# A change to a kernel

A Trainium2 kernel in Tile for eight cores. Each change is traced through the code before it is run; then its result is given, and at the end why.

## The inputs

From the reference program:

~~~python
kernel_name = 'mk_prb_d1_jaxref_r8_f38f38'
_drawn_inputs = setup_float32
def setup_float32(seed: int=0):
    np.random.seed(seed)
    _w = jnp.asarray
    def _L0_attn_setup():
        import jax, jax.numpy as jnp
        import numpy as np
        B, L, D, H = (4, 512, 256, 16)
        HD = D // H
        EPS = 1e-09
        def phi(x):
            return jax.nn.elu(x) + 1.0
        key = jax.random.key(0)
        k1, k2, k3 = jax.random.split(key, 3)
        x = jax.random.normal(k1, (B, L, D), dtype=jnp.float32)
        W_qkv = jax.random.normal(k2, (3 * D, D), dtype=jnp.float32) * D ** (-0.5)
        W_out = jax.random.normal(k3, (D, D), dtype=jnp.float32) * D ** (-0.5)
        return {'x': x, 'W_qkv': W_qkv, 'W_out': W_out}
    _L0_attn_in = _L0_attn_setup()
    def _L0_ffn_setup():
        import jax, jax.numpy as jnp
        import numpy as np
        HID = 256
        E = 8
        TOP_K = 2
        F = 176
        FS = 352
        SCALE = 2.5
        key = jax.random.key(0)
        ks = jax.random.split(key, 8)
        s = 0.02
        return {'hidden_states': jax.random.normal(ks[0], (1, 256, HID), jnp.float32), 'w_router': jax.random.normal(ks[1], (HID, E), jnp.float32) * s, 'w_gate': jax.random.normal(ks[2], (E, HID, F), jnp.float32) * s, 'w_up': jax.random.normal(ks[3], (E, HID, F), jnp.float32) * s, 'w_down': jax.random.normal(ks[4], (E, F, HID), jnp.float32) * s, 'ws_gate': jax.random.normal(ks[5], (HID, FS), jnp.float32) * s, 'ws_up': jax.random.normal(ks[6], (HID, FS), jnp.float32) * s, 'ws_down': jax.random.normal(ks[7], (FS, HID), jnp.float32) * s}
    _L0_ffn_in = _L0_ffn_setup()
    _d = {'L0_attn_x': _L0_attn_in['x'], 'L0_attn_W_qkv': _L0_attn_in['W_qkv'], 'L0_attn_W_out': _L0_attn_in['W_out'], 'L0_ffn_w_router': _L0_ffn_in['w_router'], 'L0_ffn_w_gate': _L0_ffn_in['w_gate'], 'L0_ffn_w_up': _L0_ffn_in['w_up'], 'L0_ffn_w_down': _L0_ffn_in['w_down'], 'L0_ffn_ws_gate': _L0_ffn_in['ws_gate'], 'L0_ffn_ws_up': _L0_ffn_in['ws_up'], 'L0_ffn_ws_down': _L0_ffn_in['ws_down']}
    _x0 = _d['L0_attn_x']
    _d['L0_attn_x'] = jax.random.normal(jax.random.fold_in(jax.random.key(0), 1), (4, 512, 256), dtype=_x0.dtype)
    del _x0
    return _d
def setup_float32(seed=0):
    import zlib
    import numpy as np
    out = dict(_drawn_inputs(seed))
    spreads = {}
    factors = {'L0_ffn_ws_gate': 2.882,
     'L0_ffn_ws_up': 2.852,
     'L0_ffn_ws_down': 2.846,
     'L0_ffn_w_router': 8.432}
    for name, (base, spread) in spreads.items():
        noise = np.random.default_rng([zlib.crc32(name.encode()), seed]).standard_normal(out[name].shape)
        drawn = base * np.exp(spread * noise) if base else spread * noise
        out[name] = jnp.asarray(drawn.astype(out[name].dtype))
    for name, factor in factors.items():
        out[name] = (out[name] * factor).astype(out[name].dtype)
    return out
def setup_inputs():
    return {k: jnp.asarray(v).astype(jnp.bfloat16) for k, v in setup_float32(0).items()}
~~~

## The kernel

This version passes the check below.

~~~python
import concourse.bass as bass
import concourse.tile as tile
from concourse import mybir
from concourse.libnrt import (
    PhysicalAddress,
    get_dma_mask_from_physical,
    logical_to_physical_core_id,
)
from concourse.masks import make_identity
BF = mybir.dt.bfloat16
F32 = mybir.dt.float32
ACT = mybir.ActivationFunctionType
ALU = mybir.AluOpType
GROUPS = [list(range(8))]
ORDER = """
plr wqT k lg lc123 q kE g2 mx qE km lc4 g8 kf ex T1 v qm max ks qf dn us minea kv s8 g6 s2 rec mr gs rr s6 kvs
ss cexp g4 mineb cbx hs pc gu s4 wdg cb u11 wdl ss2 sg11 g10 hs2 g0 sg01 carry s10 num D0hs sg12 s0 u00 T2
sg10 u01 sg02 den u12 sg00 u02 h01 u10 Ln h02 pw Exp D0h1 h00 woT D0h2 ao0 ao1 D0h0 h10 D0ao h12 D1hs F0 D1ao
D1h0 h11 D1h2 D1h1 F1
"""
BANK = {
    "xt0": 7, "xt1": 6, "wvt": 5, "wkt": 4, "xr": 3, "pwm": 2, "wqt": 0, "plr": 1, "k": 2, "q": 3, "g2": 4,
    "g8": 5, "v": 6, "ks": 7, "us": 1, "g6": 0, "gs": 2, "kvs": 3, "g4": 5, "pc": 6, "gu": 4, "u11": 0, "g10":
    2, "g0": 1, "acc0": 5, "u00": 6, "u01": 4, "u12": 2, "u02": 1, "u10": 3, "pw": 7, "acc1": 4,
}
ON_POOL = {"00", "02", "12", "ao1"}
def input_shard_spec():
    every_core = ("core_a", "core_b", "hbm")
    return {
        "L0_attn_x": (("core_a", "core_b"), "hbm", None),
        "L0_ffn_w_gate": (every_core, None, None),
        "L0_ffn_w_up": (every_core, None, None),
    }
def kernel(tc: tile.TileContext, ins: dict, outs: list) -> None:
    nc = tc.nc
    x_d = ins["L0_attn_x"]
    out_d = outs[0]
    P, T, D = 128, 256, 256
    E, F, FS = 8, 176, 352
    NJ = E * F // P
    with (
        tc.sbuf_pool(name="const", bufs=1) as cp,
        tc.sbuf_pool(name="work", bufs=1) as wp,
        tc.psum_pool(name="banks", bufs=1) as pp,
        tc.manual_schedule(),
    ):
        def sb(name, shape, dt=F32):
            return wp.tile(shape, dt, name=name)
        ps_tiles = {}
        def psum(name, shape, dt=F32):
            if name not in ps_tiles:
                ps_tiles[name] = pp.tile(shape, dt, name="p_" + name, tag=f"bank{BANK[name]}")
            return ps_tiles[name]
        x_sb = sb("x_sb", [P, 2, D], BF)
        wk_sb = sb("wk_sb", [P, 2, D], BF)
        wv_sb = sb("wv_sb", [P, 2, D], BF)
        wq_sb = sb("wq_sb", [P, 2, D], BF)
        wo_sb = sb("wo_sb", [P, 2, D], BF)
        wr_sb = sb("wr_sb", [P, 2, E], BF)
        wsg_sb = sb("wsg_sb", [P, 2, FS], BF)
        wsu_sb = sb("wsu_sb", [P, 2, FS], BF)
        wsd_sb = sb("wsd_sb", [P, 3, D], BF)
        wg_sb = sb("wg_sb", [P, 2, E, F], BF)
        wu_sb = sb("wu_sb", [P, 2, E, F], BF)
        wd_sb = sb("wd_sb", [P, NJ, D], BF)
        wg1_sb = sb("wg1_sb", [P, 2, F], BF)
        wu1_sb = sb("wu1_sb", [P, 2, F], BF)
        dma = nc.sync.dma_start
        wqkv_v = ins["L0_attn_W_qkv"][:, :].rearrange("(o p) d -> p o d", p=P)
        dma(out=x_sb[:], in_=x_d[:, :, :].rearrange("b (t p) d -> p (b t) d", p=P))
        nc.scalar.dma_start(out=wk_sb[:], in_=wqkv_v[:, 2:4, :])
        nc.scalar.dma_start(out=wv_sb[:], in_=wqkv_v[:, 4:6, :])
        dma(out=wg1_sb[:], in_=ins["L0_ffn_w_gate"][:, :, :].rearrange("e (p k) f -> p (e k) f", k=2))
        dma(out=wq_sb[:], in_=wqkv_v[:, 0:2, :])
        dma(out=wu1_sb[:], in_=ins["L0_ffn_w_up"][:, :, :].rearrange("e (p k) f -> p (e k) f", k=2))
        dma(out=wr_sb[:], in_=ins["L0_ffn_w_router"][:, :].rearrange("(p k) e -> p k e", k=2))
        dma(out=wo_sb[:], in_=ins["L0_attn_W_out"][:, :].rearrange("(o p) d -> p o d", p=P))
        dma(out=wsg_sb[:], in_=ins["L0_ffn_ws_gate"][:, :].rearrange("(p k) f -> p k f", k=2))
        dma(out=wsu_sb[:], in_=ins["L0_ffn_ws_up"][:, :].rearrange("(p k) f -> p k f", k=2))
        nc.scalar.preload_act_table_set("natural_log_exp_and_others")
        warm = sb("warm", [P, 512], BF)
        nc.vector.memset(warm[:], 0.0)
        ident = sb("ident", [P, P], BF)
        make_identity(nc, ident[:])
        ones = sb("ones", [P, P], BF)
        nc.gpsimd.memset(ones[:], 1.0)
        upper = sb("upper", [P, T], BF)
        nc.gpsimd.memset(upper[:], 1.0)
        nc.gpsimd.affine_select(
            upper[:], upper[:], pattern=[[1, T]], compare_op=ALU.is_ge, fill=0.0, base=0, channel_multiplier=-1
        )
        eps9 = sb("eps9", [P, 1])
        nc.vector.memset(eps9[:], 1e-9)
        eps5 = sb("eps5", [P, 1])
        nc.vector.memset(eps5[:], 1e-5)
        every = sb("every", [P, 9, 4])
        nc.gpsimd.memset(every[:, 0, :], 0.0)
        pieces = ((0, 0, D), (1, 0, D))
        stage = [sb(f"stage{n}", [P, d1 - d0], BF) for n, (t, d0, d1) in enumerate(pieces)]
        gath = [sb(f"gath{t}", [P, 8, D], BF) for t in range(2)]
        cc_cm = tc.collective(
            replica_groups=GROUPS,
            shared_outs=[every[:, 1:9, :], gath[0][:], gath[1][:], wg_sb[:], wu_sb[:]],
            sems=10,
        )
        cc = cc_cm.__enter__()
        pwm = psum("pwm", [P, 512])
        for _ in range(4):
            nc.tensor.matmul(pwm[:], warm[:, 0:P], warm[:], start=True, stop=True)
        def fill():
            nc.tensor.matmul(pwm[:, 0:T], warm[:, 0:P], warm[:, 0:T], start=True, stop=True)
        fill()
        for n, (dst, src) in enumerate(((wg_sb, wg1_sb), (wu_sb, wu1_sb))):
            inc = cc.remote_dma_broadcast_einops(
                dst[:], src[:], remote_sem=cc.sems[n], repeat="R p k f -> S p k R f"
            )
            cc.wait_inc(cc.sems[n], inc, acquire=[dst[:]])
        dma(out=wsd_sb[:, 0:2, :], in_=ins["L0_ffn_ws_down"][0:256, :].rearrange("(o p) d -> p o d", p=P))
        dma(out=wsd_sb[0:96, 2, :], in_=ins["L0_ffn_ws_down"][256:352, :])
        def wtrans(w, name):
            pt = psum(name, [P, 2, 2, P], BF)
            for k in range(2):
                for o in range(2):
                    nc.tensor.transpose(pt[:, k, o, :], w[:, o, k::2], ident[:])
            return pt
        xn = sb("xn", [P, 2, D], BF)
        xrT = sb("xrT", [P, 2, T], BF)
        xT = sb("xT", [P, 2, T], BF)
        wkT = sb("wkT", [P, 2, 2, P], BF)
        wvT = sb("wvT", [P, 2, 2, P], BF)
        wqT = sb("wqT", [P, 2, 2, P], BF)
        st = sb("st", [P, 2, 6])
        mv = sb("mv", [P, 2, 2])
        rstd = sb("rstd", [P, 2])
        pxr = psum("xr", [P, 2, T], BF)
        for t in range(2):
            for k in range(2):
                nc.tensor.transpose(pxr[:, k, t * P : (t + 1) * P], x_sb[:, t, k::2], ident[:])
        for t in range(2):
            nc.vector.bn_stats(st[:, t, :], x_sb[:, t, :])
        for t in range(2):
            nc.vector.bn_aggr(mv[:, t, :], st[:, t, :])
        nc.scalar.activation(rstd[:], mv[:, :, 1], ACT.Ln, bias=eps5[:])
        nc.scalar.activation(rstd[:], rstd[:], ACT.Exp, scale=-0.5)
        nc.scalar.copy(xrT[:], pxr[:])
        pk = wtrans(wk_sb, "wkt")
        pv = wtrans(wv_sb, "wvt")
        nc.scalar.copy(wvT[:], pv[:])
        fill()
        for t in range(2):
            nc.vector.tensor_scalar(
                xn[:, t, :], x_sb[:, t, :], mv[:, t, 0:1], rstd[:, t : t + 1], op0=ALU.subtract, op1=ALU.mult
            )
            px = psum(f"xt{t}", [P, 2, P], BF)
            for k in range(2):
                nc.tensor.transpose(px[:, k, :], xn[:, t, k::2], ident[:])
        nc.vector.tensor_copy(wkT[:], pk[:])
        for t in range(2):
            nc.vector.tensor_copy(xT[:, :, t * P : (t + 1) * P], ps_tiles[f"xt{t}"][:])
        wtrans(wq_sb, "wqt")
        ke, kr, qe, qr = (sb(n, [P, 2, D], BF) for n in ("ke", "kr", "qe", "qr"))
        kf = sb("kf", [P, 2, D], BF)
        kv = sb("kv", [P, 2, D], BF)
        qf = sb("qf", [P, 2, T])
        mine = sb("mine", [P, 4])
        carry = sb("carry", [P, 4])
        lg = sb("lg", [P, 3, E])
        lc = sb("lc", [P, 2, E])
        mx = sb("mx", [P, 2])
        ex = sb("ex", [P, 2, E])
        m8 = sb("m8", [P, 2, 8])
        dn = sb("dn", [P, 2])
        rr = sb("rr", [P, 2, E])
        cexp = sb("cexp", [P, 2, E, 16], BF)
        cb = sb("cb", [P, T], BF)
        ss = sb("ss", [P, 3, T], BF)
        hs = sb("hs", [P, 3, T], BF)
        s = sb("s", [P, NJ, T], BF)
        sg = sb("sg", [P, NJ, T], BF)
        h = sb("h", [P, NJ, T], BF)
        den = sb("den", [P, 2, T])
        num = sb("num", [P, 2, T])
        rden = sb("rden", [P, 2, T])
        ao = sb("ao", [P, 2, T], BF)
        woT = sb("woT", [P, 2, D], BF)
        pid = nc.gpsimd.partition_id()
        idx = nc.gpsimd.snap((pid % 2) * pid)
        wgv = wg_sb[:].rearrange("p k e (q j) -> p k (e q) j", j=NJ)
        wuv = wu_sb[:].rearrange("p k e (q j) -> p k (e q) j", j=NJ)
        tok = [slice(0, P), slice(P, T)]
        wide = lambda ap: ap.unsqueeze(2).to_broadcast([P, 2, E])
        groups = ((0, 4), (4, 8), (8, 11))
        steps = {}
        def step(f):
            steps[f.__name__[3:]] = f
            return f
        def mm(out, lhsT, rhs, first, last):
            nc.tensor.matmul(out, lhsT, rhs, start=first, stop=last)
        @step
        def do_plr():
            p = psum("plr", [P, 3, E])
            for t in range(2):
                for k in range(2):
                    mm(p[:, t, :], xrT[:, k, tok[t]], wr_sb[:, k, :], k == 0, k == 1)
            for k in range(2):
                mm(p[:, 2, :], ones[:], wr_sb[:, k, :], k == 0, k == 1)
        @step
        def do_wqT():
            nc.vector.tensor_copy(wqT[:], ps_tiles["wqt"][:])
        def proj_t(name, wT):
            p = psum(name, [P, 2, D])
            for t in range(2):
                for k in range(2):
                    mm(p[:, t, :], xT[:, k, tok[t]], wT[:, k, :, :].rearrange("p a b -> p (a b)"), k == 0, k == 1)
        @step
        def do_k():
            proj_t("k", wkT)
        @step
        def do_v():
            proj_t("v", wvT)
        @step
        def do_q():
            p = psum("q", [P, 2, T])
            for i in range(2):
                for k in range(2):
                    mm(p[:, i, :], wqT[:, k, i, :], xT[:, k, :], k == 0, k == 1)
        @step
        def do_kE():
            nc.scalar.activation(ke[:], ps_tiles["k"][:], ACT.Exp)
        @step
        def do_qE():
            nc.scalar.activation(qe[:], ps_tiles["q"][:], ACT.Exp)
        @step
        def do_km():
            nc.vector.tensor_scalar(kr[:], ke[:], 1.0, None, op0=ALU.min)
        @step
        def do_qm():
            nc.vector.tensor_scalar(qr[:], qe[:], 1.0, None, op0=ALU.min)
        @step
        def do_kf():
            nc.vector.scalar_tensor_tensor(kf[:], ps_tiles["k"][:], 1.0, kr[:], op0=ALU.add, op1=ALU.max)
        @step
        def do_qf():
            nc.vector.scalar_tensor_tensor(qf[:], ps_tiles["q"][:], 1.0, qr[:], op0=ALU.add, op1=ALU.max)
        @step
        def do_kv():
            nc.vector.tensor_tensor(kv[:], ps_tiles["v"][:], kf[:], op=ALU.mult)
        def running(name, src):
            p = psum(name, [P, 2, T])
            for i in range(2):
                f = slice(i * P, (i + 1) * P)
                mm(p[:, i, 0:P], src[:, 0, f], upper[:, 0:P], True, True)
                mm(p[:, i, P:T], src[:, 0, f], upper[:, P:T], True, False)
                mm(p[:, i, P:T], src[:, 1, f], upper[:, 0:P], False, True)
        @step
        def do_ks():
            running("ks", kf)
        @step
        def do_kvs():
            running("kvs", kv)
        @step
        def do_minea():
            nc.vector.tensor_copy(mine[:, 0:2], ps_tiles["ks"][:, :, T - 1])
        @step
        def do_mineb():
            nc.vector.tensor_copy(mine[:, 2:4], ps_tiles["kvs"][:, :, T - 1])
        @step
        def do_wdg():
            nc.vector.memset(wd_sb[0:1, 0, 0:1], 0.0)
        @step
        def do_wdl():
            nc.sync.dma_start(
                out=wd_sb[:], in_=ins["L0_ffn_w_down"][:, :, :].flatten_outer_dims().rearrange("(p j) d -> p j d", j=NJ)
            )
        @step
        def do_cbx():
            inc = cc.remote_dma_broadcast_einops(
                every[:, 1:9, :], mine[:], remote_sem=cc.sems[2], repeat="R p f -> S p R f"
            )
            cc.wait_inc(cc.sems[2], inc, acquire=[every[:, 1:9, :]])
        @step
        def do_carry():
            nc.gpsimd.tensor_copy(carry[:], every[:, bass.ds(idx, 1), :].rearrange("p a f -> p (a f)"))
        @step
        def do_lg():
            nc.scalar.copy(lg[:], ps_tiles["plr"][:])
        @step
        def do_lc123():
            nc.gpsimd.tensor_tensor(
                lc[:], lg[:, 2:3, :].to_broadcast([P, 2, E]), wide(mv[:, :, 0]), op=ALU.mult
            )
            nc.gpsimd.tensor_tensor(lc[:], lg[:, 0:2, :], lc[:], op=ALU.subtract)
            nc.gpsimd.tensor_tensor(lc[:], lc[:], wide(rstd[:]), op=ALU.mult)
        @step
        def do_mx():
            nc.vector.tensor_reduce(mx[:], lc[:], axis=mybir.AxisListType.X, op=ALU.max)
        @step
        def do_lc4():
            nc.gpsimd.tensor_tensor(lc[:], lc[:], wide(mx[:]), op=ALU.subtract)
        @step
        def do_ex():
            nc.scalar.activation(ex[:], lc[:], ACT.Exp)
        @step
        def do_max():
            for t in range(2):
                nc.vector.max(m8[:, t, :], ex[:, t, :])
        @step
        def do_dn():
            nc.gpsimd.tensor_tensor(dn[:], m8[:, :, 0], m8[:, :, 1], op=ALU.add)
            nc.gpsimd.tensor_scalar(dn[:], dn[:], 0.4, None, op0=ALU.mult)
            nc.gpsimd.memset(m8[:, :, 2:8], -1.0)
        @step
        def do_mr():
            for t in range(2):
                nc.vector.match_replace(rr[:, t, :], m8[:, t, :], ex[:, t, :], 0.0)
        @step
        def do_rec():
            nc.vector.reciprocal(dn[:], dn[:])
        @step
        def do_rr():
            nc.gpsimd.tensor_tensor(rr[:], ex[:], rr[:], op=ALU.subtract)
            nc.gpsimd.tensor_tensor(rr[:], rr[:], wide(dn[:]), op=ALU.mult)
        @step
        def do_cexp():
            nc.gpsimd.tensor_copy(cexp[:], rr[:].unsqueeze(3).to_broadcast([P, 2, E, 16]))
        @step
        def do_pc():
            p = psum("pc", [P, T], BF)
            for t in range(2):
                nc.tensor.transpose(p[:, tok[t]], cexp[:, t, :, :].rearrange("p a b -> p (a b)"), ident[:])
        @step
        def do_cb():
            nc.vector.tensor_copy(cb[:], ps_tiles["pc"][:])
        @step
        def do_T1():
            nc.scalar.preload_act_table_set("silu_and_others")
        @step
        def do_T2():
            nc.scalar.preload_act_table_set("natural_log_exp_and_others")
        def shared_mm(name, w):
            p = psum(name, [P, 2, T])
            for i in range(2):
                for k in range(2):
                    mm(p[:, i, :], w[:, k, i * P : (i + 1) * P], xT[:, k, :], k == 0, k == 1)
        @step
        def do_gs():
            shared_mm("gs", wsg_sb)
        @step
        def do_us():
            shared_mm("us", wsu_sb)
        @step
        def do_gu():
            p = psum("gu", [P, 2, T])
            for i, w in enumerate((wsg_sb, wsu_sb)):
                for k in range(2):
                    mm(p[:96, i, :], w[:, k, 256:352], xT[:, k, :], k == 0, k == 1)
        @step
        def do_ss():
            nc.scalar.activation(ss[:, 0:2, :], ps_tiles["gs"][:], ACT.Silu)
        @step
        def do_ss2():
            nc.scalar.activation(ss[:96, 2, :], ps_tiles["gu"][:96, 0, :], ACT.Silu)
        @step
        def do_hs():
            nc.vector.tensor_tensor(hs[:, 0:2, :], ps_tiles["us"][:], ss[:, 0:2, :], op=ALU.mult)
        @step
        def do_hs2():
            nc.vector.tensor_tensor(hs[:96, 2, :], ps_tiles["gu"][:96, 1, :], ss[:96, 2, :], op=ALU.mult)
        def gate(j):
            p = psum(f"g{j}", [P, 2, T])
            for i in range(min(2, NJ - j)):
                for k in range(2):
                    mm(p[:, i, :], wgv[:, k, :, j + i], xT[:, k, :], k == 0, k == 1)
        def silu(j):
            n = min(2, NJ - j)
            nc.scalar.activation(s[:, j : j + n, :], ps_tiles[f"g{j}"][:, :n, :], ACT.Silu)
        def weigh(t, g):
            a, b = groups[g]
            eng = nc.gpsimd if f"{t}{g}" in ON_POOL else nc.vector
            eng.tensor_tensor(
                sg[:, a:b, tok[t]], s[:, a:b, tok[t]], cb[:, tok[t]].unsqueeze(1).to_broadcast([P, b - a, P]),
                op=ALU.mult,
            )
        def up(t, g):
            a, b = groups[g]
            p = psum(f"u{t}{g}", [P, 4, P])
            for j in range(a, b):
                for k in range(2):
                    mm(p[:, j - a, :], wuv[:, k, :, j], xT[:, k, tok[t]], k == 0, k == 1)
        def hidden(t, g):
            a, b = groups[g]
            nc.vector.tensor_tensor(
                h[:, a:b, tok[t]], ps_tiles[f"u{t}{g}"][:, : b - a, :], sg[:, a:b, tok[t]], op=ALU.mult
            )
        @step
        def do_den():
            for i in range(2):
                nc.vector.scalar_tensor_tensor(
                    den[:, i, :], ps_tiles["ks"][:, i, :], carry[:, i : i + 1], qf[:, i, :], op0=ALU.add, op1=ALU.mult
                )
        @step
        def do_num():
            for i in range(2):
                nc.vector.scalar_tensor_tensor(
                    num[:, i, :], ps_tiles["kvs"][:, i, :], carry[:, 2 + i : 3 + i], qf[:, i, :], op0=ALU.add, op1=ALU.mult
                )
        @step
        def do_Ln():
            nc.scalar.activation(rden[:], den[:], ACT.Ln, bias=eps9[:])
        @step
        def do_Exp():
            nc.scalar.activation(rden[:], rden[:], ACT.Exp, scale=-1.0)
        def attend(t):
            eng = nc.gpsimd if f"ao{t}" in ON_POOL else nc.vector
            eng.tensor_tensor(ao[:, :, tok[t]], num[:, :, tok[t]], rden[:, :, tok[t]], op=ALU.mult)
        @step
        def do_pw():
            p = psum("pw", [P, 2, 2, P], BF)
            for k in range(2):
                for o in range(2):
                    nc.tensor.transpose(p[:, k, o, :], wo_sb[:, o, k * P : (k + 1) * P], ident[:])
        @step
        def do_woT():
            nc.scalar.mul(woT[:], ps_tiles["pw"][:].rearrange("p k o d -> p k (o d)"), 0.25)
        out_v = out_d[:, :, :].rearrange("b (r t p) d -> p t (b r) d", t=2, p=P)
        def down(n, what):
            t, d0, d1 = pieces[n]
            p = psum(f"acc{n}", [P, d1 - d0])
            if what == "hs":
                ab = [(hs[:, i, tok[t]], wsd_sb[:, i, :]) for i in range(2)]
                ab += [(hs[0:96, 2, tok[t]], wsd_sb[0:96, 2, :])]
            elif what == "ao":
                ab = [(ao[:, k, tok[t]], woT[:, k, :]) for k in range(2)]
            else:
                ab = [(h[:, j, tok[t]], wd_sb[:, j, :]) for j in range(*groups[int(what[1])])]
            for a, b in ab:
                todo = left[n]
                left[n] -= 1
                mm(p[:], a, b[:, d0:d1], todo == 5 + NJ, todo == 1)
        left = [5 + NJ] * len(pieces)
        bands = [[slice(r, r + n) for r in range(0, P, n)] for n in (64, 32)]
        landed = [cc.sems[4:6], cc.sems[6:10]]
        finished = []
        def finish(n):
            t, d0, d1 = pieces[n]
            finished.append(t)
            last_of_tile = finished.count(t) == sum(q[0] == t for q in pieces)
            nc.vector.tensor_tensor(stage[n][:], ps_tiles[f"acc{n}"][:], x_sb[:, t, d0:d1], op=ALU.add)
            nc.scalar.copy(gath[t][:, 0, d0:d1], stage[n][:])
            for arm in tc.SwitchCoreId(
                [mybir.EngineType.Pool, mybir.EngineType.SP, mybir.EngineType.Activation], n=256
            ):
                rank = arm.logical % 8
                here = arm.pa.phys
                phys = [
                    logical_to_physical_core_id(arm.logical - rank + r, arm.node_id_4, trn_type="TRN2")
                    for r in range(8)
                ]
                if rank == 0:
                    if last_of_tile:
                        total = sum(bin(get_dma_mask_from_physical(p, here)).count("1") for p in phys[1:])
                        for q, rows in enumerate(bands[t]):
                            cc.wait_inc(landed[t][q], total, acquire=[gath[t][rows, 1:8, :]])
                        for q, rows in enumerate(bands[t]):
                            (nc.sync, nc.scalar)[q % 2].dma_start(out=out_v[rows, t, :, :], in_=gath[t][rows, :, :])
                else:
                    pa = PhysicalAddress.from_phys(phys[0])
                    mask = get_dma_mask_from_physical(here, phys[0])
                    for q, rows in enumerate(bands[t]):
                        cc.remote_dma(
                            out_ap=gath[t][rows, rank, d0:d1],
                            in_ap=stage[n][rows, :],
                            remote_sem=landed[t][q],
                            local_sem=cc.sems[3],
                            pid=pa.pnc,
                            routing_id=pa.rid,
                            dma_engine_mask=mask,
                        )
                    if len(finished) == len(pieces):
                        cc.wait_inc(
                            cc.sems[3],
                            sum(map(len, bands)) * bin(mask).count("1"),
                            acquire_for_writing=[a[:] for a in stage],
                            block_collective=True,
                        )
        for j in range(0, NJ, 2):
            steps[f"g{j}"] = lambda j=j: gate(j)
            steps[f"s{j}"] = lambda j=j: silu(j)
        for t in range(2):
            steps[f"ao{t}"] = lambda t=t: attend(t)
            for g in range(3):
                steps[f"u{t}{g}"] = lambda t=t, g=g: up(t, g)
                steps[f"sg{t}{g}"] = lambda t=t, g=g: weigh(t, g)
                steps[f"h{t}{g}"] = lambda t=t, g=g: hidden(t, g)
        for n in range(len(pieces)):
            steps[f"F{n}"] = lambda n=n: finish(n)
            for what in ("hs", "ao", "h0", "h1", "h2"):
                steps[f"D{n}{what}"] = lambda n=n, what=what: down(n, what)
        for name in ORDER.split():
            steps[name]()
        cc_cm.__exit__(None, None, None)
~~~

## The check

Each version is built for the chip and then run in the instruction-level simulator with its race detector on. The run must end, and the outputs must be finite and agree with the reference within bounds. A version can fail by a data race, a semaphore race, a deadlock, NaN or inf, wrong values, a read of memory that it has not written, or a refusal by the build. The simulator fills memory that was never written with NaN and refuses most reads of bytes that still belong to an earlier tile. Tile gives a tile its slot at its first write; tiles of one tag take their slots in the order in which the code first writes them, while other ready work may be reordered; a deadlock over slots is found when the kernel is built.

## Change 1, to the kernel above

~~~diff
--- before.py
+++ after.py
@@ -140,8 +140,7 @@
             nc.vector.bn_stats(st[:, t, :], x_sb[:, t, :])
         for t in range(2):
             nc.vector.bn_aggr(mv[:, t, :], st[:, t, :])
-        nc.scalar.activation(rstd[:], mv[:, :, 1], ACT.Ln, bias=eps5[:])
-        nc.scalar.activation(rstd[:], rstd[:], ACT.Exp, scale=-0.5)
+        nc.gpsimd.tensor_scalar(rstd[:], mv[:, :, 1], 1e-5, -0.5, op0=ALU.add, op1=ALU.pow)
         nc.scalar.copy(xrT[:], pxr[:])
         pk = wtrans(wk_sb, "wkt")
         pv = wtrans(wv_sb, "wvt")
~~~

### Trace

1. The single hunk removes two ScalarE instructions: `Ln` of `mv[:, :, 1]` with bias `eps5`, then the in-place `Exp` with scale -0.5. It adds one GpSimd `tensor_scalar` that reads `mv[:, :, 1]` and writes `rstd[:]`, with immediates 1e-5 and -0.5 and ops add then pow. It touches SBUF tiles `mv` [P,2,2], `rstd` [P,2] and `eps5` [P,1]. No PSUM bank, tag or semaphore index is named.

2. Value. The old pair gives exp(-0.5·ln(var + 1e-5)). The new form gives (var + 1e-5)^(-0.5), the same function with add applied first. For inputs from a normal draw, var over 256 columns is near 1, so `rstd` is near 1. Even at var = 0 the base is 1e-5 and the result about 316, which is finite. A negative base would need a negative variance, which `bn_aggr` of real rows does not give.

3. Shapes. `mv[:, :, 1]` is [P,2] with element step 2, so 8 bytes between fp32 elements. `rstd[:]` is [P,2] dense. Both have two elements per partition over 128 partitions, both are fp32 at 4-byte multiples, and dim 0 steps one row. The access stays within `mv`'s four elements: indices 1 and 3.

4. Is the engine allowed these operands? Both tiles come from `wp`, an SBUF pool, so the rule that GpSimd has no PSUM access is not touched. The kernel already issues the two-op-capable form there: `nc.gpsimd.tensor_scalar(dn[:], dn[:], 0.4, None, op0=ALU.mult)`. Whether Pool's microcode takes `pow` the Trainium skill does not say. Nothing printed refuses it, but this stays as residual risk.

5. Who writes `mv` before the read? `nc.vector.bn_aggr(mv[:, t, :], st[:, t, :])` for t = 0 and t = 1, both traced earlier. That is VectorE to GpSimd, a cross-engine read after write on a tile, and Tile derives that wait from the access history. `tc.manual_schedule()` sits over the body; the printed lines contain no hand-written waits for ordinary tiles, so dependencies are still Tile's.

6. Who reads `rstd`? The first is the VectorE `tensor_scalar` for xn, with `rstd[:, t : t + 1]` as pointer scalar at t = 0 and 1. It is traced after the new write and now waits on Pool instead of ScalarE. The second is `do_lc123`, whose third instruction reads `wide(rstd[:])` on GpSimd. This is now a same-engine dependency: does it matter that Q7 cores are not ordered against each other? Core k serves partitions 16k to 16k+15 in both instructions, with no partition shift, so no core reads another's bytes. Tile also records this dependency. There is no later write of `rstd`.

7. Could the Pool queue hang? Ahead of the new instruction are memsets, `affine_select`, identity building, and the two weight broadcasts with `cc.wait_inc(cc.sems[n], inc, acquire=[dst[:]])`. The engine that blocks in `wait_inc` is not printed. Take the worst case, Pool: the broadcasts read only `wg1_sb` and `wu1_sb`, loaded by sync DMAs whose issue does not depend on `rstd`. Every peer sends from the same early point, before any norm work. So the wait drains, then `rstd` is produced, then `xn`, `xT` and the projections. The edge is Pool after broadcast after DMA, and nothing returns to `rstd`.

8. Behind it on Pool come `partition_id`, `snap`, `lc123`, and so on. VectorE ahead of its wait has only `bn_stats` and `bn_aggr`, which need `x_sb`. TensorE waiting on `xn` holds `xt0`/`xt1` in banks 7 and 6; their evacuation on VectorE follows `xn` as before. No cycle appears.

9. What left with the removed block? ScalarE no longer waits for `mv` before `nc.scalar.copy(xrT[:], pxr[:])`. That copy has its own dependency on the TensorE transposes into bank 3. `wvT`'s copy likewise reads bank 5 after `wtrans`. The first later Exp is `do_kE`, and `preload_act_table_set("natural_log_exp_and_others")` still precedes it with no other preload before `T1`, so the active set is right.

10. `eps5` is still allocated and filled by `nc.vector.memset(eps5[:], 1e-5)`, with no reader. An unread write leaves no unwritten read and its 4 bytes change nothing. `eps9` keeps its reader in `do_Ln`.

11. Precision. `rstd` feeds bf16 `xn` and the fp32 router logits. Replacing a spline Ln/Exp pair by a pow moves it by small fp32 amounts, towards the exact value; only near-tied experts could notice.

12. Weighing: no race, cycle, unwritten read or value fault is found. The riskiest access is the Pool write of `rstd` read by VectorE as a pointer scalar, closed by Tile's tracked dependency; the open point is `pow` on Pool. The forecast is a pass, with a build refusal as the main alternative.

Verdict before the run: it passes the check (chance of passing: 84 in 100).

### Result

The version was refused by the build.

~~~text
AssertionError: tensor_scalar on nc.gpsimd: op0=add and op1=pow must each be one of bypass, add, subtract, mult, max, min, is_equal, is_gt, is_ge, is_le, is_lt, the Pool engine's TENSOR_SCALAR op set (neuron-cc: NCC_IXCG966 "Instruction engine check failed (Pool)"; a bit-vector op pair is a Vector-engine-only form there, NCC_IBIR766). not_equal and the bit-vector ops run on nc.vector.tensor_scalar; divide, pow, mod and abs_max on neither engine's tensor_scalar
~~~

## Trying a fix

The build refused the added `nc.gpsimd.tensor_scalar(rstd[:], mv[:, :, 1], 1e-5, -0.5, op0=ALU.add, op1=ALU.pow)`. The message lists the Pool op set; `add` is in it and `pow` is not. Step 4 left this open as residual risk. The message also rules `pow` out on VectorE's `tensor_scalar`, so a change of engine cures nothing. The repair has to supply (var + 1e-5)^(-0.5) from accepted operations without restoring ScalarE's `Ln` and `Exp`. With v = var + 1e-5, y = 1/(0.5v + 0.5) never exceeds v^(-0.5), so the step y(1.5 - 0.5vy²) converges from it for every positive v. Pool has the add and mult, and VectorE has the `reciprocal` that `do_rec` uses. No other printed line uses `pow`.

~~~diff
--- before.py
+++ after.py
@@ -141,5 +141,14 @@
         for t in range(2):
             nc.vector.bn_aggr(mv[:, t, :], st[:, t, :])
-        nc.gpsimd.tensor_scalar(rstd[:], mv[:, :, 1], 1e-5, -0.5, op0=ALU.add, op1=ALU.pow)
+        vh = sb("vh", [P, 2])
+        yy = sb("yy", [P, 2])
+        nc.gpsimd.tensor_scalar(vh[:], mv[:, :, 1], 1e-5, -0.5, op0=ALU.add, op1=ALU.mult)
+        nc.gpsimd.tensor_scalar(rstd[:], vh[:], -1.0, 0.5, op0=ALU.mult, op1=ALU.add)
+        nc.vector.reciprocal(rstd[:], rstd[:])
+        for _ in range(4):
+            nc.gpsimd.tensor_tensor(yy[:], rstd[:], rstd[:], op=ALU.mult)
+            nc.gpsimd.tensor_tensor(yy[:], yy[:], vh[:], op=ALU.mult)
+            nc.gpsimd.tensor_scalar(yy[:], yy[:], 1.5, None, op0=ALU.add)
+            nc.gpsimd.tensor_tensor(rstd[:], rstd[:], yy[:], op=ALU.mult)
         nc.scalar.copy(xrT[:], pxr[:])
         pk = wtrans(wk_sb, "wkt")
~~~

Every Pool op is now `add` or `mult`, so the refusal goes. For v from 0.65 to 1.4 the start is within about 3 percent, and four rounds bring the error to fp32 rounding. The two new tiles take 8 bytes of data per partition each. Pool now waits once for VectorE's `reciprocal`, which needs only Pool's earlier write, so no cycle forms. A changed choice between near-tied experts is the main remaining risk, and a small one. Chance of passing: 91 in 100.

The patched version passed the check.

The run confirms that the build accepts the Pool and VectorE chain and that its values pass; the patched version was not run on a chip. The patch cures the fault for the check and keeps `rstd` off ScalarE, but gives up the single Pool instruction and full accuracy at tiny variances: at var = 0 four rounds reach about 10, not 316. "Every Pool op is now `add` or `mult`" is false: `do_lc123` has `op=ALU.subtract`.

## Why change 1 failed

The builder checks both ops of a `tensor_scalar` on `nc.gpsimd` against a fixed list, and it does so while the instruction is being built, before any schedule, value or race is examined. The rule comes from the message. Before the change the inverse square root came from two ScalarE table functions, which that rule does not govern. Operand shapes, dtypes and memory play no part.

On a chip. The build refuses this version, so no program exists and nothing reaches a chip.

The trace in hindsight. Step 4 went wrong. It asked whether GpSimd may take the instruction, and closed most of the doubt with `nc.gpsimd.tensor_scalar(dn[:], dn[:], 0.4, None, op0=ALU.mult)`. That line shows only that a single `mult` is accepted; it says nothing of a second op or of `pow`. "Nothing printed refuses it" turned an absent rule into a small residual, and step 12 still gave the pass first place although it named this very point as open.

The printed code held a warning. Every elementwise arithmetic op issued on GpSimd in the kernel before the change is mult, add or subtract, and `do_Ln`/`do_Exp` form the attention reciprocal by ScalarE tables, as the removed pair did for `rstd`. The Trainium skill's page "ScalarE: Activation LUTs" also sends `Rsqrt` through a VectorE reciprocal and a `Sqrt`. These are hints; the list itself stands only in the message.

Step 7 took as its worst case that Pool blocks in `cc.wait_inc`. By default that call executes nothing and holds no engine, so the worst case does not arise there. The conclusion that no cycle forms is unaffected. Step 8 says that VectorE has only `bn_stats` and `bn_aggr` ahead of its wait; the memsets of `warm`, `eps9` and `eps5` stand there too, but they wait for nothing, so its conclusion holds as well.

To carry over. When a change moves arithmetic to `nc.gpsimd.tensor_scalar`, check each of `op0` and `op1` against the Pool op set by name; an earlier accepted call vouches only for the op it uses, and `pow` is refused in `tensor_scalar` on the Pool and Vector engines alike.
